# A change to a kernel

A Trainium2 kernel in raw Bass. Each change is traced through the code before it is run; then its result is given, and at the end why.

## The kernel

This version passes the check below. Parts that the changes do not touch are left out, as marked.

~~~python
from contextlib import ExitStack
import numpy as np
import concourse.bass as bass
from concourse import mybir
F32 = mybir.dt.float32
F32R = mybir.dt.float32r
BF16 = mybir.dt.bfloat16
F16 = mybir.dt.float16
I32 = mybir.dt.int32
ALU = mybir.AluOpType
ACT = mybir.ActivationFunctionType
AX = mybir.AxisListType
P = 128
T = 2048
D = 256
KD = D // P
NT = T // P
BT = 512
NB = T // BT
TPB = BT // P
H, QL, KVL, DN, DR, DV = 16, 192, 64, 128, 64, 128
DQ = KVL + DR
LAT = QL + KVL + DR
SCALE = float(DN + DR) ** -0.5
# ... lines 25 to 35 left out
class Chain:
    def __init__(self, eng, sem):
        self.eng, self.sem, self.n = eng, sem, 0
    def inc(self, ins):
        self.n += 1
        ins.then_inc(self.sem, 1)
    def wait(self):
        self.eng.wait_ge(self.sem, self.n)
def f(ap):
    return ap.bitcast(F32)
def build(nc, x, w_lat, w_qn, w_qpe, w_kn, w_v, w_o, q_ln, kv_ln, cos2, sin2, gw, wg, wu, wd, sel,
          l_in, l_gate, l_b, l_lam, qg, qu, qd, sg, su, sd, out):
    with ExitStack() as whole:
        sems = {}
        def sem(name):
            if name not in sems:
                sems[name] = whole.enter_context(nc.semaphore(name))
            return sems[name]
# ... lines 54 to 57 left out
        def sb(ctx, name, shape, dt=F32):
            return ctx.enter_context(nc.sbuf_tensor(own(name), shape, dt))
        def ps(ctx, name, shape, dt=F32):
            return ctx.enter_context(nc.psum_tensor(own(name), shape, dt))
        def phase_end():
            nums = sorted(s.num for s in sems.values())
# ... lines 64 to 68 left out
        X = sb(whole, "X", [P, NT, D])
        ident = sb(whole, "ident", [P, P])
# ... lines 71 to 77 left out
        def pool_rsqrt(pool, ch, dst, src, eps, scale=1.0):
# ... lines 79 to 81 left out
        def add_normed(dve, ch, t, y, tmp, varied="v2", read="v5"):
# ... lines 83 to 86 left out
            ch.inc(dve.scalar_tensor_tensor(out=nmr[:, t:t + 1], in0=mv[:, t, 0:1], scalar=-1.0, in1=rs[:, t:t + 1],
# ... lines 88 to 91 left out
            dve.tensor_tensor(X[:, t, :], X[:, t, :], tmp, ALU.add).then_inc(sem("v6"), 1)
        with ExitStack() as att:
            kT_hi = sb(att, "kT_hi", [P, T], F32R)
            kT_lo = sb(att, "kT_lo", [P, T], F32R)
            c_hi = sb(att, "c_hi", [P, NT, 66], F16)
            c_lo = sb(att, "c_lo", [P, NT, 66], F16)
            cqT0 = sb(att, "cqT0", [P, T])
            cqT1 = sb(att, "cqT1", [QL - P, T])
            Wq0 = sb(att, "Wq0", [P, (H + 1) * DQ])
            Wq1 = sb(att, "Wq1", [QL - P, (H + 1) * DQ])
# ... lines 102 to 105 left out
            with ExitStack() as pre:
# ... lines 107 to 110 left out
                wk = sb(pre, "wk", [P, H, KVL])
                wv = sb(pre, "wv", [P, H, KVL])
# ... lines 113 to 115 left out
                kln = sb(pre, "kln", [P, KVL])
# ... lines 117 to 128 left out
                with nc.Block() as block:
                    @block.sync
                    def _(sp):
                        for g in range(4):
                            sp.dma_start(X[:, 4 * g:4 * g + 4, :], x[:, 4 * g:4 * g + 4, :]).then_inc(sem("dma_x"), 16)
# ... lines 134 to 137 left out
                    def _(act):
# ... lines 139 to 148 left out
                        for t in range(NT):
# ... lines 150 to 153 left out
                            act.activation(xnT[:, b], pt[b][:, 0:D].rearrange("p (k n) -> p k n", k=KD), ACT.Copy).then_inc(sem("a1"), 1)
# ... lines 155 to 159 left out
                            act.activation(junk[:, 0:KVL], pl[b][:, QL:QL + KVL], ACT.Square,
                                           accum_out=ss[:, t, 1:2]).then_inc(sem("a2"), 1)
                        for j in range(H // 2):
                            act.wait_ge(sem("p5"), j + 1)
                            act.activation(Wvo_hi[0:64, j], pa[j % 2][0:64, 0:D], ACT.Copy).then_inc(sem("a3"), 1)
                            act.activation(Wvo_hi[64:128, j], pa[j % 2][64:128, D:2 * D], ACT.Copy).then_inc(sem("a3"), 1)
                    @block.gpsimd
                    def _(pool):
                        ch = Chain(pool, sem("gp"))
                        pool.memset(mhalf[:], -0.5)
                        pool.memset(ident[:], 0.0)
                        ch.inc(pool.memset(identb[:], 0.0))
                        ch.inc(pool.memset(maskb[:], 0.0))
                        pool.memset(Wq0[:, H * DQ:], 0.0)
                        pool.memset(Wq1[:, H * DQ:], 0.0)
                        pool.memset(c_hi[:, :, 64:65], 1.0)
                        pool.memset(c_hi[:, :, 65:66], 0.0)
                        ch.inc(pool.memset(c_lo[:, :, 64:66], 0.0))
                        ch.wait()
                        ch.inc(pool.affine_select(out=ident[:], in_=ident[:], compare_op=ALU.not_equal, fill=1.0, base=0,
                                                  pattern=[[-1, P]], channel_multiplier=1))
                        ch.inc(pool.affine_select(out=identb[:], in_=identb[:], compare_op=ALU.not_equal, fill=1.0, base=0,
                                                  pattern=[[-1, P]], channel_multiplier=1))
                        ch.inc(pool.affine_select(out=maskb[:], in_=maskb[:], compare_op=ALU.is_ge, fill=MASKED, base=0,
# ... lines 184 to 190 left out
                        for t in range(NT):
# ... lines 192 to 194 left out
                            ch.inc(pool.tensor_scalar(rr[:, t, 0:1], ss[:, t, 0:1], 1.0 / QL, RMS_EPS, ALU.mult, ALU.add))
                            ch.inc(pool.tensor_scalar(rr[:, t, 1:2], ss[:, t, 1:2], 1.0 / KVL, RMS_EPS, ALU.mult, ALU.add))
# ... lines 197 to 199 left out
                    def _(dve):
                        ch = Chain(dve, sem("dv"))
                        def normed(t):
                            dve.wait_ge(sem("dma_x"), 64)
                            ch.inc(dve.bn_stats(stats[:, t, :], X[:, t, :]))
# ... lines 205 to 209 left out
                            dve.tensor_scalar(xn[:, t % 2, :], X[:, t, :], mv[:, t, 0:1], rs[:, t:t + 1],
                                              ALU.subtract, ALU.mult).then_inc(sem("v2"), 1)
                        normed(0)
                        for t in range(NT):
# ... lines 214 to 223 left out
                            dve.tensor_scalar(N[:, QL:QL + KVL], L[:, QL:QL + KVL], rr[:, t, 1:2], None, ALU.mult)
                            ch.inc(dve.tensor_copy(lat[:, b, 0:DR], L[:, QL + KVL:LAT]))
# ... lines 226 to 230 left out
                            ch.inc(dve.tensor_tensor(r[:, 32:64], kp[:, 0:32], sn[:, t, 32:64], ALU.mult))
                            ch.inc(dve.tensor_tensor(lat[:, b, DR:2 * DR], kp, cs[:, t, :], ALU.mult))
                            dve.tensor_copy(c_hi[:, t, 0:KVL], N[:, QL:QL + KVL]).then_inc(sem("dv"), 1)
                            ch.n += 1
                            ch.wait()
                            dve.tensor_tensor(N[:, QL + KVL:LAT], lat[:, b, DR:2 * DR], r, ALU.add).then_inc(sem("v3"), 1)
                            ch.inc(dve.tensor_tensor(c_lo[:, t, 0:KVL], N[:, QL:QL + KVL], c_hi[:, t, 0:KVL], ALU.subtract))
                            dve.wait_ge(sem("p3"), t + 1)
                            sl = slice(t * P, (t + 1) * P)
                            dve.tensor_copy(cqT0[:, sl], pk[b][:, 0:P]).then_inc(sem("v4"), 1)
                            dve.tensor_copy(cqT1[:, sl], pk[b][0:64, P:2 * P]).then_inc(sem("v4"), 1)
                            ch.inc(dve.tensor_copy(kT_hi[:, sl], pk[b][:, 2 * P:3 * P]))
                            ch.wait()
                            dve.tensor_tensor(kT_lo[:, sl], pk[b][:, 2 * P:3 * P], f(kT_hi[:, sl]), ALU.subtract).then_inc(sem("v4"), 1)
                        dve.wait_ge(sem("dma_w3"), 16 * 9)
                        for w in (wk, wv):
                            dve.tensor_tensor(w[:], w[:], kln[:].unsqueeze(1).to_broadcast([P, H, KVL]), ALU.mult).then_inc(sem("v5"), 1)
                        q0 = Wq0[:, 0:H * DQ].rearrange("p (h d) -> p h d", h=H)
                        q1 = Wq1[:, 0:H * DQ].rearrange("p (h d) -> p h d", h=H)
                        dve.tensor_scalar(q0[:, :, KVL:DQ], wqp0[:], qln0[:], None, ALU.mult)
                        dve.tensor_scalar(q1[:, :, KVL:DQ], wqp1[:], qln1[:], None, ALU.mult)
                        for g in range(2):
                            dve.wait_ge(sem("p4"), g + 1)
                            h8 = slice(8 * g, 8 * g + 8)
                            dve.tensor_scalar(q0[:, h8, 0:KVL], pt[g][:].rearrange("p (h d) -> p h d", h=8), qln0[:], None, ALU.mult)
                            dve.tensor_scalar(q1[:, h8, 0:KVL], pl[g][0:64, :].rearrange("p (h d) -> p h d", h=8), qln1[:], None, ALU.mult)
                        for j in range(H // 2):
                            dve.wait_ge(sem("a3"), 2 * j + 2)
                            dve.tensor_tensor(Wvo_lo[0:64, j], pa[j % 2][0:64, 0:D], f(Wvo_hi[0:64, j]), ALU.subtract)
                            dve.tensor_tensor(Wvo_lo[64:128, j], pa[j % 2][64:128, D:2 * D], f(Wvo_hi[64:128, j]),
                                              ALU.subtract).then_inc(sem("v6"), 1)
                    @block.tensor
                    def _(pe):
                        def transposed(t):
# ... lines 265 to 269 left out
                            for k in range(KD):
                                m = pe.transpose(pt[t % 2][:, k * P:(k + 1) * P], xn[:, t % 2, k * P:(k + 1) * P], ident[:])
# ... lines 272 to 274 left out
                        for t in range(NT):
# ... lines 276 to 283 left out
                                m = pe.matmul(pl[b][:, 0:LAT], xnT[:, b, k, :], wl[:, k, :], start=(k == 0), stop=(k == KD - 1))
                            m.then_inc(sem("p2"), 1)
                            pe.wait_ge(sem("v3"), t + 1)
                            if t >= 2:
                                pe.wait_ge(sem("v4"), 3 * (t - 1))
                            N = latn[:, b]
                            pe.transpose(pk[b][:, 0:P], N[:, 0:P], ident[:])
                            pe.transpose(pk[b][0:64, P:2 * P], N[:, P:QL], ident[:])
                            pe.transpose(pk[b][:, 2 * P:3 * P], N[:, QL:LAT], ident[:]).then_inc(sem("p3"), 1)
                        pe.wait_ge(sem("v5"), 2)
                        pe.wait_ge(sem("v4"), 3 * NT)
                        for g in range(2):
                            for j in range(8):
                                h = 8 * g + j
                                pe.matmul(pt[g][:, j * 64:(j + 1) * 64], wqn[:, h, 0:P], wk[:, h, :], start=True, stop=True)
                                m = pe.matmul(pl[g][0:64, j * 64:(j + 1) * 64], wqn[:, h, P:QL], wk[:, h, :], start=True, stop=True)
                            m.then_inc(sem("p4"), 1)
                        for j in range(H // 2):
                            if j >= 2:
                                pe.wait_ge(sem("v6"), j - 1)
                            pair = wv[:, 2 * j:2 * j + 2, :]
                            pe.matmul(pa[j % 2][:, 0:D], pair, wo[:, 2 * j, :], start=True, stop=True)
                            pe.matmul(pa[j % 2][:, D:2 * D], pair, wo[:, 2 * j + 1, :], start=True, stop=True).then_inc(sem("p5"), 1)
# ... lines 307 to 388 stand in the diff
                            turn(0)
# ... lines 390 to 464 stand in the diff
                            ch.inc(pool.tensor_tensor(q, q, cs[:, t, :], ALU.mult))
                            ch.wait()
                            pool.tensor_tensor(q, q, r, ALU.add).then_inc(sem("roped"), 1)
# ... lines 468 to 519 stand in the diff
                with nc.Fori(0, H) as h:
                    with nc.Block() as block:
                        head(block, h, False)
                    phase_end()
            with ExitStack() as op:
                OT_hi = sb(op, "OT_hi", [P, 2, 8, P], F32R)
                OT_lo = sb(op, "OT_lo", [P, 2, 8, P], F32R)
                tmp = sb(op, "tmp", [P, 2, D])
                pt = [[ps(op, f"po{b}{k}", [P, 512]) for k in range(2)] for b in range(2)]
                py = [ps(op, f"py{b}", [P, 512]) for b in range(2)]
                with nc.Block() as block:
                    @block.tensor
                    def _(pe):
                        def turn(t):
                            for k in range(2):
                                if t >= 2:
                                    pe.wait_ge(sem("v1"), 2 * (t - 2) + k + 1)
                                for j in range(4):
                                    m = pe.transpose(pt[t % 2][k][:, j * P:(j + 1) * P], O[:, t, (4 * k + j) * P:(4 * k + j + 1) * P], ident[:])
                                m.then_inc(sem("p1"), 1)
                        turn(0)
                        for t in range(NT):
                            if t + 1 < NT:
                                turn(t + 1)
# ... lines 544 to 554 left out
                    def _(act):
                        for t in range(NT):
                            for k in range(2):
# ... lines 558 to 560 left out
                                act.activation(OT_hi[:, t % 2, 4 * k:4 * k + 4], pt[t % 2][k][:].rearrange("p (j n) -> p j n", j=4),
                                               ACT.Copy).then_inc(sem("a1"), 1)
                    @block.gpsimd
                    def _(pool):
# ... lines 565 to 569 left out
                    def _(dve):
                        ch = Chain(dve, sem("dv"))
                        def split(t):
                            for k in range(2):
                                dve.wait_ge(sem("a1"), 2 * t + k + 1)
                                dve.tensor_tensor(OT_lo[:, t % 2, 4 * k:4 * k + 4], pt[t % 2][k][:].rearrange("p (j n) -> p j n", j=4),
                                                  f(OT_hi[:, t % 2, 4 * k:4 * k + 4]), ALU.subtract).then_inc(sem("v1"), 1)
# ... lines 577 to 583 left out
        def turned_norm(xT_hi, xT_lo):
            with ExitStack() as c:
                xn = sb(c, "xn", [P, 4, D])
                pt = [ps(c, f"pt{b}", [P, 512]) for b in range(4)]
                with nc.Block() as block:
                    @block.vector
                    def _(dve):
                        ch = Chain(dve, sem("dv"))
                        def centred(t):
# ... lines 593 to 595 left out
                            dve.tensor_scalar(xn[:, t % 4, :], X[:, t, :], mv[:, t, 0:1], rs[:, t:t + 1],
                                              ALU.subtract, ALU.mult).then_inc(sem("v2"), 1)
                        def low(t):
                            dve.wait_ge(sem("a1"), t + 1)
                            sl = slice(t * P, (t + 1) * P)
                            dve.tensor_tensor(xT_lo[:, :, sl], pt[t % 4][:, 0:D].rearrange("p (k n) -> p k n", k=KD),
                                              f(xT_hi[:, :, sl]), ALU.subtract).then_inc(sem("v3"), 1)
                        for t in range(NT + 4):
                            if t < NT:
                                ch.inc(dve.bn_stats(stats[:, t, :], X[:, t, :]))
# ... lines 606 to 612 left out
                    def _(pool):
# ... lines 614 to 618 left out
                    def _(pe):
                        for t in range(NT):
# ... lines 621 to 623 left out
                            for k in range(KD):
                                m = pe.transpose(pt[t % 4][:, k * P:(k + 1) * P], xn[:, t % 4, k * P:(k + 1) * P], ident[:])
                            m.then_inc(sem("p1"), 1)
                    @block.scalar
                    def _(act):
                        for t in range(NT):
                            act.wait_ge(sem("p1"), t + 1)
                            act.activation(xT_hi[:, :, t * P:(t + 1) * P], pt[t % 4][:, 0:D].rearrange("p (k n) -> p k n", k=KD),
                                           ACT.Copy).then_inc(sem("a1"), 1)
                phase_end()
        def split_weights(parts):
            with ExitStack() as c:
                width = 1760
                raw = sb(c, "raw", [P, 2, width])
                with nc.Block() as block:
                    @block.sync
                    def _(sp):
                        for n, (src, hi, lo) in enumerate(parts):
                            if n >= 2:
                                sp.wait_ge(sem("v1"), n - 1)
                            rows, cols = hi.shape[0], hi.free_size()
# ... lines 645 to 649 left out
                    def _(act):
                        for n, (src, hi, lo) in enumerate(parts):
                            act.wait_ge(sem("dma_w" if n % 2 == 0 else "dma_w2"), 16 * (n // 2 + 1))
                            rows, cols = hi.shape[0], hi.free_size()
                            r = raw[0:rows, n % 2, 0:cols]
                            if len(hi.shape) == 3:
                                r = r.rearrange("p (a b) -> p a b", a=hi.shape[1])
                            act.activation(hi, r, ACT.Copy).then_inc(sem("a1"), 1)
                    @block.vector
                    def _(dve):
                        for n, (src, hi, lo) in enumerate(parts):
                            dve.wait_ge(sem("a1"), n + 1)
                            rows, cols = hi.shape[0], hi.free_size()
                            r = raw[0:rows, n % 2, 0:cols]
                            if len(hi.shape) == 3:
                                r = r.rearrange("p (a b) -> p a b", a=hi.shape[1])
                            dve.tensor_tensor(lo, r, f(hi), ALU.subtract).then_inc(sem("v1"), 1)
                phase_end()
        def gated_ffn(xT, wg_, wu_, wd_, n_m, rows, n_routed=0, selb=None, wT=None, g_scale=None, u_scale=None, store=False):
            with ExitStack() as c:
                sgb = sb(c, "sgb", [P, 2, BT])
                hb = sb(c, "hb", [P, 2, BT])
                h_hi = sb(c, "h_hi", [P, 3, BT], F32R)
                h_lo = sb(c, "h_lo", [P, 3, BT], F32R)
                y = sb(c, "y", [P, TPB, D])
                tmp = sb(c, "tmp", [P, 2, D])
                pG = [ps(c, f"pG{b}", [P, BT]) for b in range(2)]
                pU = [ps(c, f"pU{b}", [P, BT]) for b in range(2)]
                pW = [ps(c, f"pW{b}", [P, BT]) for b in range(2)]
# ... lines 679 to 684 left out
                with nc.Block() as block:
                    @block.tensor
                    def _(pe):
                        def up(n):
                            tb, m = divmod(n, n_m)
                            b, r, ts = n % 2, rows[m], slice(tb * BT, (tb + 1) * BT)
                            fs = slice(m * P, m * P + r)
# ... lines 692 to 705 left out
                        def down(n):
# ... lines 707 to 712 left out
                            for q in range(TPB):
                                qs_ = slice(q * P, (q + 1) * P)
                                for j, (a, w) in enumerate(((h_hi, wd_[0]), (h_hi, wd_[1]), (h_lo, wd_[0]))):
# ... lines 716 to 726 left out
                    def _(act):
                        def silu(n):
# ... lines 729 to 733 left out
                            kw = {"scale": g_scale[0:r, m:m + 1]} if g_scale is not None else {}
                            act.activation(sgb[0:r, b], pG[b][0:r, :], ACT.Silu, **kw).then_inc(sem("a1"), 1)
                        silu(0)
                        for n in range(N):
# ... lines 738 to 745 left out
                            act.activation(h_hi[0:r, n % 3], hb[0:r, b], ACT.Copy).then_inc(sem("a2"), 1)
                            if n + 1 < N:
                                silu(n + 1)
                            if m == n_m - 1:
# ... lines 750 to 752 left out
                                for k in range(2):
                                    act.activation(y[:, 2 * k:2 * k + 2, :], pY[k][:], ACT.Copy).then_inc(sem("a3"), 1)
                    @block.gpsimd
                    def _(pool):
# ... lines 757 to 761 left out
                    def _(dve):
# ... lines 763 to 783 left out
                        for n in range(N):
# ... lines 785 to 789 left out
                            dve.tensor_tensor(h_lo[0:r, n % 3], hb[0:r, b], f(h_hi[0:r, n % 3]), ALU.subtract).then_inc(sem("v3"), 1)
# ... lines 791 to 795 left out
                    if store:
                        @block.sync
                        def _(sp):
                            for tb in range(NB):
                                sp.wait_ge(sem("v6"), TPB * (tb + 1))
                                sp.dma_start(out[:, tb * TPB:(tb + 1) * TPB, :], X[:, tb * TPB:(tb + 1) * TPB, :]).then_inc(sem("dma_out"), 16)
# ... lines 802 to 804 left out
        with ExitStack() as moe:
# ... lines 806 to 819 left out
            with ExitStack() as c:
# ... lines 821 to 834 left out
                with nc.Block() as block:
                    @block.sync
                    def _(sp):
# ... lines 838 to 841 left out
                    def _(pool):
# ... lines 843 to 850 left out
                    def _(act):
                        act.wait_ge(sem("dma_w2"), 16)
                        act.activation(gw_[0][:], gwr[:], ACT.Copy).then_inc(sem("a1"), 1)
                        for tb in range(NB):
                            act.wait_ge(sem("p1"), tb + 1)
                            act.activation(lgT[:, tb * BT:(tb + 1) * BT], pg[tb % 2][0:NE, :], ACT.Copy).then_inc(sem("a2"), 1)
                        act.wait_ge(sem("v2"), 1)
                        act.activation(S[:], S[:], ACT.Exp).then_inc(sem("a3"), 1)
                        for b in range(2):
                            act.wait_ge(sem("p3"), b + 1)
                            act.activation(wT[:, b * 1024:(b + 1) * 1024], pw[b][0:3 * NE, :], ACT.Copy).then_inc(sem("a4"), 1)
                    @block.tensor
                    def _(pe):
# ... lines 864 to 883 left out
                    def _(dve):
                        ch = Chain(dve, sem("dv"))
                        def step(ins):
# ... lines 887 to 901 left out
                        dve.tensor_tensor(gw_[1][:], gwr[:], f(gw_[0][:]), ALU.subtract).then_inc(sem("v1"), 1)
# ... lines 903 to 905 left out
                        dve.tensor_tensor(S[:], L[:], over(small[:, 0, :]), ALU.subtract).then_inc(sem("v2"), 1)
# ... lines 907 to 926 left out
        with ExitStack() as lru:
# ... lines 928 to 932 left out
            with ExitStack() as c:
# ... lines 934 to 945 left out
                with nc.Block() as block:
                    @block.sync
                    def _(sp):
# ... lines 949 to 951 left out
                    def _(pe):
# ... lines 953 to 972 left out
                    def _(act):
                        act.wait_ge(sem("dma_w"), 32)
                        act.wait_ge(sem("v3"), 1)
                        act.activation(z[:, 0, :], z[:, 1, :], ACT.Exp, scale=-1.0).then_inc(sem("a2"), 1)
                        for n, (tb, e, w) in enumerate(gates):
                            act.wait_ge(sem("p1"), n + 1)
                            dst = (si, al)[w][:, e, tb * BT:(tb + 1) * BT]
                            act.activation(dst, pg[n % 4][:], ACT.Sigmoid, bias=lb[:, w, e:e + 1]).then_inc(sem("a1"), 1)
                        act.wait_ge(sem("v3"), 2)
                        act.wait_ge(sem("a1"), len(gates))
                        for e in range(KD):
                            act.activation(al[:, e, :], al[:, e, :], ACT.Exp, scale=z[:, 5, e:e + 1]).then_inc(sem("a3"), 1)
                        for e in range(KD):
                            act.wait_ge(sem("v1"), e + 1)
                            act.activation(be[:, e, :], be[:, e, :], ACT.Sqrt, bias=eps[:]).then_inc(sem("a4"), 1)
                    @block.gpsimd
                    def _(pool):
# ... lines 990 to 995 left out
                    def _(dve):
                        ch = Chain(dve, sem("dv"))
                        def step(ins):
# ... lines 999 to 1036 left out
        with ExitStack() as ffn:
# ... lines 1038 to 1043 left out
            with ExitStack() as c:
# ... lines 1045 to 1047 left out
                with nc.Block() as block:
                    @block.sync
                    def _(sp):
# ... lines 1051 to 1056 left out
                    def _(dve):
# ... lines 1058 to 1067 left out
                    def _(act):
                        for k, w in enumerate((qg_, qu_, qd_)):
                            act.wait_ge(sem("v1"), 4 if k == 2 else k + 1)
                            act.activation(w[0][:], w32[k][:], ACT.Copy).then_inc(sem("a1"), 1)
# ... lines 1072 to 1126 left out
~~~

## The check

Each version is built for the chip and then run in the instruction-level simulator with its race detector on. The run must end, and the outputs must be finite and agree with the reference within bounds. A version can fail by a data race, a semaphore race, a deadlock, NaN or inf, wrong values, a read of memory that it has not written, or a refusal by the build. The simulator fills memory that was never written with NaN and refuses most reads of bytes that still belong to an earlier tile.

## Change 1, to the kernel above

~~~diff
--- before.py
+++ after.py
@@ -307,82 +307,110 @@
                 phase_end()
             O = sb(att, "O", [P, NT, H * KVL])
             with ExitStack() as loop:
-                qs = sb(loop, "qs", [P, 2, DQ])
+                qs = sb(loop, "qs", [P, 4, DQ])
                 qt = sb(loop, "qt", [P, 2, DR])
                 qT_hi = sb(loop, "qT_hi", [P, 2, P], F32R)
                 qT_lo = sb(loop, "qT_lo", [P, 2, P], F32R)
-                pr = sb(loop, "pr", [P, 2, T])
-                pT_hi = sb(loop, "pT_hi", [P, 3, BT], F16)
-                pT_lo = sb(loop, "pT_lo", [P, 3, BT], F16)
+                pr = sb(loop, "pr", [P, 3, T])
+                pT_hi = sb(loop, "pT_hi", [P, 4, BT], F16)
+                pT_lo = sb(loop, "pT_lo", [P, 4, BT], F16)
                 cmx = sb(loop, "cmx", [P, 2, 4])
-                nmx = sb(loop, "nmx", [P, 2])
+                nmx = sb(loop, "nmx", [P, 4])
                 rl = sb(loop, "rl", [P, 2])
                 pS = [ps(loop, f"pS{b}", [P, BT]) for b in range(4)]
                 pT = [ps(loop, f"pT{b}", [P, BT]) for b in range(2)]
                 pO = ps(loop, "pO", [P, BT])
                 pQ = ps(loop, "pQ", [P, BT])
-                chunks = [[(c, min(4, i % NT + 1 - 4 * c)) for c in range(i % NT // 4 + 1)] for i in range(NT + 1)]
-                first = [sum(len(chunks[j]) for j in range(i)) for i in range(NT + 1)]
-                ahead = 3
+                order = [t for k in range(NT // 2) for t in (NT - 1 - k, k)]
+                tile_at = lambda p: order[p % NT]
+                chunk = [(p, c, min(4, tile_at(p) + 1 - 4 * c)) for p in range(NT + 1) for c in range(tile_at(p) // 4 + 1)]
+                first = [next(n for n, k in enumerate(chunk) if k[0] == p) for p in range(NT + 1)] + [len(chunk)]
+                n_chunks = first[NT]
+                LEAD = first[1]
+                LAG = 2
+                QLEAD = 3
+                plan = []
+                behind = 0
+                for p in range(1, NT + 1):
+                    n = first[p + 1] - first[p]
+                    for k in range(n):
+                        plan.append(("scores", first[p] + k))
+                        last = k == n - 1
+                        if last:
+                            plan.append(("turn", p + 1))
+                        for _ in range(min(n, 2) if last else int(k < n - 2)):
+                            plan.append(("probs", behind))
+                            if behind >= LAG:
+                                plan.append(("values", behind - LAG))
+                            behind += 1
+                    plan.append(("project", p + QLEAD))
+                assert behind == n_chunks
+                plan += [("values", n_chunks - LAG + k) for k in range(LAG)]
                 def head(block, h, lead):
-                    begun = {} if lead else {"projected": 3, "q_copied": 3, "roped": 3, "q_turned": 2, "q_hi": 2, "q_lo": 2,
-                                             "scored": 1, "maximum": 1, "exped": 1}
+                    begun = {} if lead else {"projected": 1 + QLEAD, "q_copied": 1 + QLEAD, "roped": 1 + QLEAD, "q_turned": 2,
+                                             "q_hi": 2, "q_lo": 2, "scored": LEAD, "maximum": 1}
                     def done(eng, name, item):
                         n = item + 1 - begun.get(name, 0)
                         if n > 0:
                             eng.wait_ge(sem(name), n)
                     @block.tensor
                     def _(pe):
-                        def project(i):
-                            if i >= 1:
-                                done(pe, "q_hi", i - 1)
-                                done(pe, "q_lo", i - 1)
-                            sl = slice(i % NT * P, (i % NT + 1) * P)
-                            ws = slice(0, DQ) if lead else bass.ds((h + i // NT) * DQ, DQ)
+                        def project(p):
+                            turned = min(p - 1, max(1, p - QLEAD + 1))
+                            if turned >= 0:
+                                done(pe, "q_hi", turned)
+                                done(pe, "q_lo", turned)
+                            if p >= 1:
+                                done(pe, "q_copied", p - 1)
+                            t = tile_at(p)
+                            sl = slice(t * P, (t + 1) * P)
+                            ws = slice(0, DQ) if lead else bass.ds((h + p // NT) * DQ, DQ)
                             pe.matmul(pQ[:, 0:DQ], cqT0[:, sl], Wq0[:, ws], start=True, stop=False)
                             pe.matmul(pQ[:, 0:DQ], cqT1[:, sl], Wq1[:, ws], start=False, stop=True).then_inc(sem("projected"), 1)
-                        def turn(i):
-                            done(pe, "roped", i)
-                            pe.transpose(pQ[:, P:2 * P], qs[:, i % 2, :], ident[:]).then_inc(sem("q_turned"), 1)
-                        def scores(i, c, n):
-                            at = first[i] + c
+                        def turn(p):
+                            done(pe, "roped", p)
+                            if p >= 2:
+                                done(pe, "q_copied", p + QLEAD - 2)
+                            pe.transpose(pQ[:, P:2 * P], qs[:, p % 4, :], ident[:]).then_inc(sem("q_turned"), 1)
+                        def scores(at):
+                            p, c, n = chunk[at]
                             if c == 0:
-                                done(pe, "q_hi", i)
-                                done(pe, "q_lo", i)
+                                done(pe, "q_hi", p)
+                                done(pe, "q_lo", p)
                             if at >= 4:
                                 done(pe, "exped", at - 4)
                             w = max(256, n * P)
                             o, ks = pS[at % 4][:, 0:w], slice(c * BT, c * BT + w)
-                            pe.matmul(o, qT_hi[:, i % 2], kT_hi[:, ks], start=True, stop=False)
-                            pe.matmul(o, qT_hi[:, i % 2], kT_lo[:, ks], start=False, stop=False)
-                            if c == len(chunks[i]) - 1:
+                            pe.matmul(o, qT_hi[:, p % 2], kT_hi[:, ks], start=True, stop=False)
+                            pe.matmul(o, qT_hi[:, p % 2], kT_lo[:, ks], start=False, stop=False)
+                            if c == tile_at(p) // 4:
                                 pe.matmul(pS[at % 4][:, (n - 1) * P:n * P], identb[:], maskb[:], start=False, stop=False,
                                           skip_group_check=True)
-                            pe.matmul(o, qT_lo[:, i % 2], kT_hi[:, ks], start=False, stop=True).then_inc(sem("scored"), 1)
-                        def turn_probs(i, c, n):
-                            at = first[i] + c
+                            pe.matmul(o, qT_lo[:, p % 2], kT_hi[:, ks], start=False, stop=True).then_inc(sem("scored"), 1)
+                        def probs(at):
+                            p, c, n = chunk[at]
                             done(pe, "exped", at)
                             if at >= 2:
                                 done(pe, "p_hi", at - 2)
                                 done(pe, "p_lo", at - 2)
                             for k in range(n):
                                 m = pe.transpose(pT[at % 2][:, k * P:(k + 1) * P],
-                                                 pr[:, i % 2, (4 * c + k) * P:(4 * c + k + 1) * P], ident[:])
+                                                 pr[:, p % 3, (4 * c + k) * P:(4 * c + k + 1) * P], ident[:])
                             m.then_inc(sem("p_turned"), 1)
-                        def values(i, c, n):
-                            at = first[i] + c
+                        def values(at):
+                            p, c, n = chunk[at]
                             done(pe, "p_hi", at)
                             done(pe, "p_lo", at)
-                            if c == 0 and i >= 1:
-                                done(pe, "o_out", i - 1)
+                            if c == 0 and p >= 1:
+                                done(pe, "o_out", p - 1)
                             o = pO[:, 0:KVL + 1]
                             for k in range(n):
                                 ks = slice(k * P, (k + 1) * P)
                                 j = 4 * c + k
-                                hi, lo = pT_hi[:, at % 3, ks], pT_lo[:, at % 3, ks]
+                                hi, lo = pT_hi[:, at % 4, ks], pT_lo[:, at % 4, ks]
                                 pe.matmul(o, hi, c_hi[:, j, 0:KVL + 1], start=(j == 0), stop=False)
                                 pe.matmul(o, hi, c_lo[:, j, 0:KVL + 1], start=False, stop=False)
-                                m = pe.matmul(o, lo, c_hi[:, j, 0:KVL + 1], start=False, stop=(j == i))
+                                m = pe.matmul(o, lo, c_hi[:, j, 0:KVL + 1], start=False, stop=(j == tile_at(p)))
                             m.then_inc(sem("valued"), 1)
                         if lead:
                             project(0)
@@ -390,75 +418,72 @@
                             project(1)
                             turn(1)
                             project(2)
-                            scores(0, *chunks[0][0])
+                            project(3)
+                            for at in range(LEAD):
+                                scores(at)
                             return
-                        late = None
-                        for i in range(NT):
-                            nxt, own_ = chunks[i + 1], chunks[i]
-                            scores(i + 1, *nxt[0])
-                            if late:
-                                values(*late)
-                            for k in range(1, 4):
-                                if k < len(nxt):
-                                    scores(i + 1, *nxt[k])
-                                if k - 1 < min(2, len(own_)):
-                                    turn_probs(i, *own_[k - 1])
-                            turn(i + 2)
-                            for k in range(len(own_) - 1):
-                                values(i, *own_[k])
-                                if k + 2 < len(own_):
-                                    turn_probs(i, *own_[k + 2])
-                            project(i + ahead)
-                            late = (i, *own_[-1])
-                        values(*late)
+                        for step, at in plan:
+                            {"project": project, "turn": turn, "scores": scores, "probs": probs, "values": values}[step](at)
                     @block.scalar
                     def _(act):
-                        def q_out(i):
-                            done(act, "projected", i)
-                            if i >= 2:
-                                done(act, "q_turned", i - 2)
-                            act.activation(qs[:, i % 2], pQ[:, 0:DQ], ACT.Copy, scale=SCALE).then_inc(sem("q_copied"), 1)
-                        def q_hi(i):
-                            done(act, "q_turned", i)
-                            act.activation(qT_hi[:, i % 2], pQ[:, P:2 * P], ACT.Copy).then_inc(sem("q_hi"), 1)
-                        def exps(i, c, n):
-                            at = first[i] + c
+                        def q_out(p):
+                            done(act, "projected", p)
+                            if p >= 4:
+                                done(act, "q_turned", p - 4)
+                            act.activation(qs[:, p % 4], pQ[:, 0:DQ], ACT.Copy, scale=SCALE).then_inc(sem("q_copied"), 1)
+                        def q_hi(p):
+                            done(act, "q_turned", p)
+                            act.activation(qT_hi[:, p % 2], pQ[:, P:2 * P], ACT.Copy).then_inc(sem("q_hi"), 1)
+                        def exp(at):
+                            p, c, n = chunk[at]
                             if c == 0:
-                                done(act, "maximum", i)
-                                if i >= 2:
-                                    done(act, "p_turned", first[i - 1] - 1)
-                            act.activation(pr[:, i % 2, c * BT:c * BT + n * P], pS[at % 4][:, 0:n * P], ACT.Exp,
-                                           bias=nmx[:, i % 2:i % 2 + 1]).then_inc(sem("exped"), 1)
-                        def p_hi(i, c, n):
-                            at = first[i] + c
+                                done(act, "maximum", p)
+                                if p >= 3:
+                                    done(act, "p_turned", first[p - 2] - 1)
+                            act.activation(pr[:, p % 3, c * BT:c * BT + n * P], pS[at % 4][:, 0:n * P], ACT.Exp,
+                                           bias=nmx[:, p % 4:p % 4 + 1]).then_inc(sem("exped"), 1)
+                        def p_hi(at):
+                            n = chunk[at][2]
                             done(act, "p_turned", at)
-                            if at >= 3:
-                                done(act, "valued", at - 3)
-                            act.activation(pT_hi[:, at % 3, 0:n * P], pT[at % 2][:, 0:n * P], ACT.Copy).then_inc(sem("p_hi"), 1)
+                            if at >= 4:
+                                done(act, "valued", at - 4)
+                            act.activation(pT_hi[:, at % 4, 0:n * P], pT[at % 2][:, 0:n * P], ACT.Copy).then_inc(sem("p_hi"), 1)
                         if lead:
                             q_out(0)
                             q_hi(0)
                             q_out(1)
                             q_hi(1)
                             q_out(2)
-                            exps(0, *chunks[0][0])
+                            q_out(3)
                             return
-                        for i in range(NT):
-                            for c in chunks[i][:2]:
-                                p_hi(i, *c)
-                            q_hi(i + 2)
-                            for k in range(4):
-                                if k < len(chunks[i + 1]):
-                                    exps(i + 1, *chunks[i + 1][k])
-                                if k + 2 < len(chunks[i]):
-                                    p_hi(i, *chunks[i][k + 2])
-                            q_out(i + ahead)
+                        exped = 0
+                        scored = LEAD
+                        for step, at in plan:
+                            if step == "scores":
+                                while exped <= at - 4:
+                                    exp(exped)
+                                    exped += 1
+                                if at + 1 in first and at + 1 > scored:
+                                    scored = at + 1
+                            elif step == "turn":
+                                q_hi(at)
+                            elif step == "probs":
+                                while exped <= at:
+                                    exp(exped)
+                                    exped += 1
+                                p_hi(at)
+                                for _ in range(2):
+                                    if exped < min(scored, n_chunks):
+                                        exp(exped)
+                                        exped += 1
+                            elif step == "project":
+                                q_out(at)
                     @block.gpsimd
                     def _(pool):
                         ch = Chain(pool, sem("gp"))
-                        for i in range(0, ahead) if lead else range(ahead, NT + ahead):
-                            done(pool, "q_copied", i)
-                            q, r, t = qs[:, i % 2, KVL:DQ], qt[:, i % 2], i % NT
+                        for p in range(0, 1 + QLEAD) if lead else range(1 + QLEAD, NT + 1 + QLEAD):
+                            done(pool, "q_copied", p)
+                            q, r, t = qs[:, p % 4, KVL:DQ], qt[:, p % 2], tile_at(p)
                             ch.inc(pool.tensor_tensor(r[:, 0:32], q[:, 32:64], sn[:, t, 0:32], ALU.mult))
                             ch.inc(pool.tensor_tensor(r[:, 32:64], q[:, 0:32], sn[:, t, 32:64], ALU.mult))
                             ch.wait()
@@ -468,52 +493,56 @@
                     @block.vector
                     def _(dve):
                         ch = Chain(dve, sem("dv"))
-                        def q_lo(i):
-                            done(dve, "q_hi", i)
-                            dve.tensor_tensor(qT_lo[:, i % 2], pQ[:, P:2 * P], f(qT_hi[:, i % 2]), ALU.subtract).then_inc(sem("q_lo"), 1)
-                        def maximum(i, c, n):
-                            at, n_c = first[i] + c, len(chunks[i])
-                            if c == 0 and i >= 2:
-                                done(dve, "exped", first[i - 1] - 1)
+                        def q_lo(p):
+                            done(dve, "q_hi", p)
+                            dve.tensor_tensor(qT_lo[:, p % 2], pQ[:, P:2 * P], f(qT_hi[:, p % 2]), ALU.subtract).then_inc(sem("q_lo"), 1)
+                        def maximum(at):
+                            p, c, n = chunk[at]
+                            n_c = tile_at(p) // 4 + 1
+                            if c == 0 and p >= 4:
+                                done(dve, "exped", first[p - 3] - 1)
                             done(dve, "scored", at)
-                            whole_ = nmx[:, i % 2:i % 2 + 1]
+                            whole_ = nmx[:, p % 4:p % 4 + 1]
                             if n_c == 1:
                                 dve.tensor_reduce(whole_, pS[at % 4][:, 0:n * P], AX.X, ALU.max, negate=True).then_inc(sem("maximum"), 1)
                                 return
-                            ch.inc(dve.tensor_reduce(cmx[:, i % 2, c:c + 1], pS[at % 4][:, 0:n * P], AX.X, ALU.max))
+                            ch.inc(dve.tensor_reduce(cmx[:, p % 2, c:c + 1], pS[at % 4][:, 0:n * P], AX.X, ALU.max))
                             if c == n_c - 1:
                                 ch.wait()
-                                dve.tensor_reduce(whole_, cmx[:, i % 2, 0:n_c], AX.X, ALU.max, negate=True).then_inc(sem("maximum"), 1)
-                        def p_lo(i, c, n):
-                            at = first[i] + c
+                                dve.tensor_reduce(whole_, cmx[:, p % 2, 0:n_c], AX.X, ALU.max, negate=True).then_inc(sem("maximum"), 1)
+                        def p_lo(at):
+                            n = chunk[at][2]
                             done(dve, "p_hi", at)
-                            dve.tensor_tensor(pT_lo[:, at % 3, 0:n * P], pT[at % 2][:, 0:n * P], pT_hi[:, at % 3, 0:n * P],
+                            dve.tensor_tensor(pT_lo[:, at % 4, 0:n * P], pT[at % 2][:, 0:n * P], pT_hi[:, at % 4, 0:n * P],
                                               ALU.subtract).then_inc(sem("p_lo"), 1)
-                        def o_out(i):
-                            done(dve, "valued", first[i] + len(chunks[i]) - 1)
-                            ch.inc(dve.reciprocal(rl[:, i % 2:i % 2 + 1], pO[:, KVL:KVL + 1]))
+                        def o_out(p):
+                            done(dve, "valued", first[p + 1] - 1)
+                            ch.inc(dve.reciprocal(rl[:, p % 2:p % 2 + 1], pO[:, KVL:KVL + 1]))
                             ch.wait()
-                            dve.tensor_scalar(O[:, i, bass.ds(h * KVL, KVL)], pO[:, 0:KVL], rl[:, i % 2:i % 2 + 1], None,
+                            dve.tensor_scalar(O[:, tile_at(p), bass.ds(h * KVL, KVL)], pO[:, 0:KVL], rl[:, p % 2:p % 2 + 1], None,
                                               ALU.mult).then_inc(sem("o_out"), 1)
                         if lead:
                             q_lo(0)
                             q_lo(1)
-                            maximum(0, *chunks[0][0])
+                            for at in range(LEAD):
+                                maximum(at)
                             return
-                        for i in range(NT):
-                            nxt, own_ = chunks[i + 1], chunks[i]
-                            maximum(i + 1, *nxt[0])
-                            if i >= 1:
-                                o_out(i - 1)
-                            for k in range(1, 4):
-                                if k < len(nxt):
-                                    maximum(i + 1, *nxt[k])
-                                if k - 1 < min(2, len(own_)):
-                                    p_lo(i, *own_[k - 1])
-                            q_lo(i + 2)
-                            for c in own_[2:]:
-                                p_lo(i, *c)
-                        o_out(NT - 1)
+                        turned = None
+                        for step, at in plan:
+                            if step != "values" and turned is not None:
+                                p_lo(turned)
+                                turned = None
+                            if step == "scores":
+                                maximum(at)
+                            elif step == "turn":
+                                q_lo(at)
+                            elif step == "probs":
+                                turned = at
+                            elif step == "values" and at + 1 in first:
+                                o_out(chunk[at][0])
+                            if step == "values" and turned is not None:
+                                p_lo(turned)
+                                turned = None
                 with nc.Block() as block:
                     head(block, 0, True)
                 phase_end()
~~~

### Trace

1. Hunks in order.
 - Buffers: `qs` 2→4 slots, `pr` 2→3 (+8192 bytes per partition), `pT_hi`/`pT_lo` 3→4 (+1024 each), `nmx` 2→4 columns. PSUM is unchanged: pS 4, pT 2, pO, pQ, eight banks.
 - Schedule: `order` interleaves tiles 15,0,14,1,...,8,7; `chunk`, `first`, `plan` replace `chunks`; LEAD = 4, LAG = 2, QLEAD = 3. `begun` changes.
 - TensorE: `project`, `turn`, `scores`, `probs`, `values` walk `plan`.
 - ScalarE: `q_out`, `q_hi`, `exp`, `p_hi`, with a lookahead.
 - Pool: RoPE on `qs[:, p % 4]`, `qt[:, p % 2]`.
 - VectorE: `maximum`, `p_lo`, `o_out` follow `plan`.

2. Numbers. Chunks per position, t//4+1: p0 (t15) 4, p1 (t0) 1, p2 (t14) 4, p3 (t1) 1, p4 (t13) 4, p5 1, p6 (t12) 4, p7 (t3) 1, p8 (t11) 3, p9 (t4) 2, 3, 2, 3, 2, p14 (t8) 3, p15 (t7) 2; p16 (t15) 4. first = 0,4,5,9,10,14,15,19,20,23,25,28,30,33,35,38,40,44. n_chunks = 40.

3. Does `assert behind == n_chunks` hold? Probs per p: n=1 gives min(1,2)=1; n=2: k=0 gives int(0<0)=0, last 2; n=3: k=0 1, k=1 0, last 2, so 3; n=4: 1,1,0,2. Each gives n. The sum over p=1..16 is 44−4 = 40. It holds, and values run 0..37 plus 38, 39.

4. The loop carry. `nc.Fori` runs head(h, False) 16 times, and the steady loop ends with work on p=16..19 for the next head. Slots: qs p%4: 16→0, 19→3, consistent. qT p%2: 16→0, 17→1, consistent. pS at%4: at 40→0, consistent. nmx 16%4 = 0, consistent. qt has no carried data. `pr` p%3: 16%3 = 1 against 0, but are exps carried? exp is limited: lookahead `exped < min(scored, n_chunks)` stops at 40, and `while exped <= at - 4` at scores 43 reaches 39. None of the next head's exps run, and lead does none. So pr carries nothing. cmx is used only within maximum.

5. `begun` against lead. Lead does project 0..3, q_out 0..3, roped 0..3 (`range(0, 4)`), turns 0 and 1 with q_hi, q_lo 0,1, scores 0..3, and maximum(0) at the last chunk: one "maximum" increment. begun: 4,4,4,2,2,2,4,1. In steady: project p+3 from p=1, items 4..19, 16 counts; turn 2..17; scores 4..43; maximum items 1..16. `done` uses item+1−begun; consistent. phase_end clears semaphores, lines left out, as in the old structure. In lead, project(2) waits turned = min(1, max(1,0)) = 1: q_hi and q_lo 2. In the kernel, the lines around `project(0)` include `turn(0)`.

6. Lead pQ hazards (one bank shared by project columns 0:128 and turn columns 128:256). project(0), turn(0) waits roped 0, which follows q_copied 0. project(1): turned = min(0, max(1,−1)) = 0, waits q_lo 0 and q_copied 0. turn(1) waits roped 1, following q_copied 1. project(2): q_lo 1, q_copied 1. project(3): turned = min(2, max(1,1)) = 1; q_copied 2. Ordered. Then scores write pS only.

7. Steady pQ. Plan for p: turn(p+1) then project(p+3). turn(p+1) waits q_copied(p+1+3−2 = p+2), the latest project, and roped(p+1). Has the earlier transpose been read? project(p+2) before it waited turned = p+2−2 = p, q_lo(p). So turn(p+1) does not collide with q_lo(p), since project(p+2) waited on it earlier. project(p+3): turned = min(p+2, max(1,p+1)) = p+1, q_hi and q_lo of p+1: finished. q_copied(p+2) too. First trip, p=1: turn(2) waits q_copied(3): 3+1−4 = 0, carried, no wait; roped 2 carried. project(4): q_lo(2): count 1; q_copied(3) carried. ScalarE q_copied and VectorE q_lo both reading pQ: q_out(p+3) runs after projected(p+3), which followed q_lo(p+1); q_lo(p+2) follows turn(p+2), which waited q_copied(p+3). No collision.

8. qs slots. q_out(p) overwrites slot p%4 after q_turned(p−4): the transpose read it. Pool finished before the transpose (roped). q_out(4): q_turned(0), carried. Lines 460-464 and context show Pool waits `ch.wait()`; `qt` p%2: Pool is in order; r of p+2 is rewritten after the `q += r` of p. Does the next position write `r` while that add still reads it? The write goes to the other qt slot; two positions later a chain wait on the Pool is between, but the roped add increments "roped", not gp. The add of p is followed by position p+1's ops with gp waits, and each Q7 core serves its own partitions in order, so p+2's write cannot pass p's read on the same core. Additionally q_copied(p+2)... is not directly dependent on roped(p). Could the race detector object? Position p+4 aside, the plan gives q_out(p+2) only after project(p+2), which waits q_lo(p), which follows turn(p), which waited roped(p). In lead, project(2) waits q_lo(1), also after roped 0. That closes it.

9. qT slots. q_hi(p+1) overwrites slot (p+1)%2, read by scores of p−1. turn(p+1) on TensorE is issued after scores p−1, and matmuls complete in order, so q_turned(p+1) implies the scores ended. The last score of p precedes turn in the plan. q_lo likewise after q_hi. At the carry, turn(17) follows scores(43).

10. pS. scores(at) waits exped(at−4); exp reads pS after maximum(p), which covers all its chunks' maxima. Is exp available before? ScalarE's scores step runs exp up to at−4. Deadlock question: exp(at−4) needs maximum of its position, whose last chunk must already be scored. scores(4) (p1) needs exp(0), maximum(0) carried. scores 5 (p2 c0) needs exp 1; ... scores(8) (p2 c3) needs exp(4): p1, maximum(1), scored at 4. scores(9) needs exp(5): p2, whose chunks 5..8 are scored. Generally at−4 belongs to an earlier position, or a 4-chunk position's own chunk only if it had 5. Fine.

11. Lookahead on ScalarE: may exp run for a position not scored on TensorE before something ScalarE must do? `scored` becomes at+1 only at a position's last chunk, which precedes in plan. The exp needs maximum(p): VectorE handles "scores" in plan order. Its waits before then include earlier p_lo and o_out, earlier in plan. VectorE p_lo(probs b) is held until the following values step; o_out for values may run before p_lo: `elif step == "values" and at+1 in first: o_out` precedes p_lo(turned). o_out needs valued(b−2), TensorE issues values(b−2) after probs(b), which waits p_lo(b−2), emitted earlier. values(b−2) waits p_hi/p_lo(b−2). No dependence on p_lo(b). Good.

12. pr slots and exp waits. exp at c==0 of p≥3 waits p_turned(first[p−2]−1), the last chunk of p−3. Is that possible? Lookahead: after p_hi(at) on ScalarE, exps up to two ahead. Could exp of p be attempted before TensorE issues probs of p−3's last chunk? exped is scored-limited. probs trail: by the end of p's scores in plan, `behind` = first[p+1]−4, that is p=1:1, p=2:5, p=3:6. At p=4 end, scored = 14, behind 10 after the step; p−3 = 1's last chunk is 4, long turned. With p=3 lookahead needs p_turned(3): scored becomes 10 at scores(9), then probs(5): fine. The forced exps at scores p16 (at 43 → exp 39, p15) need p_turned(34), behind is ≥35 by then: position 15's end gives behind 36. Fine.

13. nmx/cmx. maximum writes nmx p%4 after exped(first[p−3]−1), the last of p−4. cmx p%2: c==0 of p after the final reduce of p−2, on the same engine; is it ordered? Old code used the same parity, but with a wait exped(p−2). Now p waits only exped of p−4. The final reduce of p−2 increments "maximum", not dv. With 4-chunk positions on even p: cmx[0] columns are rewritten at p=2 after the reduce of p=0. Does VectorE wait transitively on maximum(p−2)? `done(dve,"scored",at)`: scores(at) waits exped(at−4). p=4 c0 at=10: exped(6), position 2, whose exp waited maximum(2). p=2: at 5, exped(1), p0, whose maximum is in the earlier block. p=8 at 20: exped(16), p6. p=10 (at 25): exped(21), p8. p=11 (at 28): exped(24), p9. p=13 (33): exped(29) = p11. p=15 (38): exped(34) = p13. p=14 (35): exped(31) p12; p=16 (40): exped(36) p14. p=12 (30): exped(26) p10. p=9 → p7 has no cmx. All closed through scored; c≥1 rewrites follow.

14. pT and pT_hi. probs(at) waits p_hi, p_lo(at−2): bank free. p_hi slot at%4 waits valued(at−4); p_lo writes after p_hi(at), so also ordered. p_hi(at) wait needs values(at−4), in plan before probs(at): values(at−4) follows probs(at−2). p_lo and p_hi on one pT bank: p_lo waits p_hi. VectorE's delayed p_lo(38), p_lo(39): probs(39) is followed by values(37), flushing it. The first two probs flush at the next step. probs(0),(1) then non-values steps: flushed.

15. pO. values c==0 waits o_out(p−1). o_out(p) is emitted when values end at+1 in first: at=3: first contains 4. Deadlock: values(4) waits o_out(0), VectorE emits it at values(3), then p_lo(5), fine. Last: at=39, 40 in first, o_out(15). `o_out` reads pO while TensorE is idle there: the next position waits. `rl` p%2: reciprocal of p follows valued(p), which follows o_out(p−1). `ch.inc`, `ch.wait` order the scalar.

16. VectorE "values" at 3 in plan but o_out ahead of p_lo(turned) where maximum order matters: scores after. Could o_out(p) wait valued that TensorE issues after a scores step needing exps needing later VectorE maximum? Both follow plan order, so no.

17. ScalarE at the probs step: `while exped <= at: exp`, needed chunk scored? at ≤ behind, trailing by ≥4 at a position's end. Early: p=1 k=0: probs(0). p=2 k=0, scores(5), probs(1). k=3 probs(3),(4): exps(4..) position 1. Lookahead exps overwrite nothing else. For p=1, scored starts 4; scores(4) sets 5; after probs(0): exps 1,2 (0 done at scores(4)). ScalarE turn(2) q_hi comes before. Does lookahead exp(at) require p_turned issued after? No, step 12. Yet at n=3 position, p=8: ends 23, behind 19; lookahead ≤23, p=8 needs p_turned(14): fine.

18. Causal mask and width. `c == tile_at(p)//4` marks the diagonal chunk; n there is t+1−4c, mask at (n−1)*P. w = max(256, n*P); t=0: n=1, w=256, c=0, reading kT columns 0..255. Mask inside. values stop at j == tile. For t=15, p=16: `tile_at(16)` = 15, `h + 16//16`; Wq has H+1 heads, zeroed. O index uses tile_at. Pool sn/cs use tile_at(p).

19. exp lookahead versus pS reading by VectorE: exp(at) on bank at%4 follows maximum(p); maximum of other chunks uses other banks. When p is multi-chunk, maximum covers all. scores(at) after exped(at−4). Fine.

20. Space. Growth is 4·... qs 1024, pr 8192, pT 2048, nmx 8: about 11 KiB. Loop-time total visible: X 16384, kT 16384, c 4224, cqT 16384, Wq 17408, O 65536, loop pr 24576, pT 8192, qs 2048, about 8 KiB Wvo each lines left out (hi and lo 8×256×4 = 8192 each if so), cs and sn 8192: roughly 187 to 190 KiB plus small ones, under about 208 KiB, though the total is not fully formable.

21. Semaphore values: "exped" 40 per iteration, "gp" Chain with Pool alone; single-engine increments each. The hidden `lines 25-35`, phase_end are unchanged.

22. Weighing: no fault found. The riskiest access is the `cmx[:, p % 2, c:c + 1]` rewrite with its direct wait weakened to p−4; it closes through `done(pe, "exped", at - 4)` and `done(dve, "scored", at)`. The next riskiest is the shared pQ bank, closed by `done(pe, "q_copied", p + QLEAD - 2)`. The forecast is a pass, with residual risk in the unseen space total.

Verdict before the run: it passes the check (chance of passing: 84 in 100).

### Result

The version passed the check.

## Why change 1 passed

A near version deadlocked:

~~~text
DeadlockException: Deadlock detected!
simulate(): machine quiescent with 15 timeline(s) still parked — deadlock:
  Core 0: PE waits for ACT, ACT waits for PE.
  The program has branches, so an instruction said to be still to come may never run.
  Core 0: PE is stuck at I-1163 (EventSemaphore, just before kernel.py:368): q_hi (Sem130) is 2 and must be >= 3. ACT I-2396 (Activation, kernel.
~~~

From that version to this one:

~~~diff
--- before.py
+++ after.py
@@ -357,5 +357,5 @@
                     def _(pe):
                         def project(p):
-                            turned = p - QLEAD + 1 if p > QLEAD else p - 1
+                            turned = min(p - 1, max(1, p - QLEAD + 1))
                             if turned >= 0:
                                 done(pe, "q_hi", turned)
@@ -370,6 +370,6 @@
                         def turn(p):
                             done(pe, "roped", p)
-                            if p >= 1:
-                                done(pe, "q_copied", p + QLEAD - 1 if p > 1 else p)
+                            if p >= 2:
+                                done(pe, "q_copied", p + QLEAD - 2)
                             pe.transpose(pQ[:, P:2 * P], qs[:, p % 4, :], ident[:]).then_inc(sem("q_turned"), 1)
                         def scores(at):
~~~

It holds because no TensorE wait names an item that only a later TensorE instruction can lead to. The tightest place is the start-up block. It issues `turn(0)` and `turn(1)` only, so `q_hi` can reach 2 there, and then calls `project(3)`. The line `turned = min(p - 1, max(1, p - QLEAD + 1))` gives min(2, max(1, 1)) = 1, a wait for 2.

The near version's `p - QLEAD + 1 if p > QLEAD else p - 1` gives 2 at p = 3, because 3 is not above `QLEAD`. In the lead block `begun` is empty, so the wait asks for 3. The message prints this: `q_hi (Sem130) is 2 and must be >= 3`. ACT waits for PE, likely in `q_out(3)`, which needs `projected` from the blocked `project(3)`; the message is cut off before naming that wait.

The second hunk removes a further cycle (not run). The old `turn(2)` would wait for `q_copied` of item 2 + 3 − 1 = 4, yet the plan puts `project(4)` after `turn(2)`. The new wait names item 3, made in the lead block. The shared bank stays protected: each `turn` from 2 on waits for the latest projection's copy, and each `project` from 3 on waits for the `q_hi` and `q_lo` of item p − 2.

The rule comes from the code and the message.

On a chip. No chip run of this version is shown, and a pass in the simulator leaves that open.

The trace in hindsight. The forecast was right. Step 6 decided it: it evaluates `project(3)` in the lead block and gets `turned` = 1, within the two turns made there; step 7 does the same for the steady block.

Step 12 is false where it says exps of p15 "need p_turned(34)": `first[p - 2] - 1` is `first[13] - 1` = 32. The count behind is 36, so its conclusion stands.

Step 20 is false in "roughly 187 to 190 KiB": its listed items, with 8 KiB for each Wvo, add to 195712 bytes, 191.1 KiB. It rested on left-out shapes; the pass settles that the space suffices.

Steps 5 and 21 left `phase_end` partly unseen; the pass settles that for the simulator. Step 22 ranks `cmx` above pQ, though the near failure lay in the pQ waits.

To carry over. When a software pipeline's lead distance grows, evaluate each wait's item formula at the last start-up item and the first steady one, and check that this item is not one that only a later instruction on the waiting engine's queue can lead to.
